# A change to a kernel

A Trainium2 kernel in raw Bass. Each change is traced through the code before it is run; then its result is given, and at the end why.

## The inputs

The reference program's inputs, by name, type and shape:

~~~text
r_dense_features: float32 [512, 128]
ids: int32 [512, 26]
tbl_0: float32 [1000, 128]
tbl_1: float32 [12500, 128]
tbl_2: float32 [1250, 128]
tbl_3: float32 [1000, 128]
tbl_4: float32 [1000, 128]
tbl_5: float32 [1000, 128]
tbl_6: float32 [125000, 128]
tbl_7: float32 [1000, 128]
tbl_8: float32 [1250, 128]
tbl_9: float32 [12500, 128]
tbl_10: float32 [1250, 128]
tbl_11: float32 [1000, 128]
tbl_12: float32 [12500, 128]
tbl_13: float32 [12500, 128]
tbl_14: float32 [12500, 128]
tbl_15: float32 [1000, 128]
tbl_16: float32 [12500, 128]
tbl_17: float32 [1000, 128]
tbl_18: float32 [1000, 128]
tbl_19: float32 [1000, 128]
tbl_20: float32 [12500, 128]
tbl_21: float32 [1000, 128]
tbl_22: float32 [1250, 128]
tbl_23: float32 [1250, 128]
tbl_24: float32 [1250, 128]
tbl_25: float32 [1250, 128]
W_top1: float32 [607, 512]
b_top1: float32 [512]
W_top2: float32 [512, 256]
b_top2: float32 [256]
W_top3: float32 [256, 1]
~~~

## The kernel

This version passes the check below.

~~~python
from contextlib import ExitStack
import concourse.bass as bass
from concourse import mybir
BATCH = 512
FEATURES = 26
DIM = 128
TILE = 128
TILES = BATCH // TILE
HIDDEN1 = 512
HIDDEN2 = 256
SLOT_PITCH = 32
ONEHOT_TABLES = [0, 3, 4, 5, 7, 11, 15]
ONEHOT_ROWS = 1000
ACT_CHUNKS = 1
SLOTS = FEATURES + 1
GATHERED_TABLES = [f for f in range(FEATURES) if f not in ONEHOT_TABLES]
N_ONEHOT = len(ONEHOT_TABLES)
N_GATHERED = len(GATHERED_TABLES)
DENSE_SLOT = N_ONEHOT
FIRST_GATHERED_SLOT = N_ONEHOT + 1
SLOT_FEATURE = ONEHOT_TABLES + [FEATURES] + GATHERED_TABLES
COLUMNS = SLOTS - 1
PAIR_CHUNKS = -(-COLUMNS // 4)
FOLDED_CHUNKS = [2, 4, 5, 6]
FOLDED_WEIGHTS = {2: PAIR_CHUNKS, 4: 4, 5: 5, 6: PAIR_CHUNKS + 1}
WEIGHT_CHUNKS = PAIR_CHUNKS + 2
def place_of(f, k):
    if k < 8:
        return 64 + 16 * (k % 4) + 2 * f + k // 4, PAIR_CHUNKS - 1
    if k < 16:
        return 32 * (k % 4) + 2 * f + k // 4 - 2, 2
    return 32 * (k % 4) + f, k // 4
def dlrm_tower(nc, gather_ids, onehot_ids, onehot_biases, tables, dense_t, w_pairs, w_dense_a, w_dense_b,
               b1, w2, b2, w3, identity, out):
    F32, I32 = mybir.dt.float32, mybir.dt.int32
    F16, F32R = mybir.dt.float16, mybir.dt.float32r
    ALU, ACT = mybir.AluOpType, mybir.ActivationFunctionType
    ROW_CHUNKS = -(-ONEHOT_ROWS // 128)
    DVE_CHUNKS = ROW_CHUNKS - ACT_CHUNKS
    LAST_ROWS = ONEHOT_ROWS - 128 * (ROW_CHUNKS - 1)
    UPPER_BITS = -(1 << 12)
    BATCH_T = 4
    BATCHES = -(-N_GATHERED // BATCH_T)
    BATCH_SIZE = [min(BATCH_T, N_GATHERED - BATCH_T * b) for b in range(BATCHES)]
    GROUP = 4
    DOT_ROWS = (GROUP - 1) * SLOT_PITCH + COLUMNS
    PHASE = 8
    PHASES = TILE // GROUP // PHASE
    FOLDED_TILES = TILES - 1
    WARMING = 64
    CHUNKS1 = HIDDEN1 // 128
    CHUNKS2 = HIDDEN2 // 128
    ctx = ExitStack()
    with ctx:
        def sb(name, shape, dt=F32):
            return ctx.enter_context(nc.sbuf_tensor(name, shape, dt))
        def pb(name, shape):
            return ctx.enter_context(nc.psum_tensor(name, shape, F32))
        def sem(name):
            return ctx.enter_context(nc.semaphore(name))
        gather_idx = sb("gather_idx", [128, TILES, N_GATHERED], I32)
        rows = sb("rows", [128, 2, N_GATHERED, DIM])
        embT = sb("embT", [128, BATCH, SLOT_PITCH])
        pairs = sb("pairs", [128, 2, PAIR_CHUNKS, TILE])
        ident = sb("ident", [128, 128])
        ids_i = sb("ids_i", [128, 2, BATCH], I32)
        ids_h = sb("ids_h", [128, 2, BATCH], F16)
        bias = sb("bias", [128, 2 + ACT_CHUNKS])
        distance = sb("distance", [128, BATCH], F16)
        zeros = sb("zeros", [128, 128], F16)
        table = sb("table", [128, 2, ROW_CHUNKS, DIM])
        masked = sb("masked", [128, 2, ROW_CHUNKS, DIM], I32)
        high = sb("high", [128, 2, ROW_CHUNKS, DIM], F32R)
        low = sb("low", [128, 2, ROW_CHUNKS, DIM], F32R)
        onehot = sb("onehot", [128, 2, ROW_CHUNKS, BATCH], F32R)
        denseT = sb("denseT", [128, BATCH])
        wp = sb("wp", [128, WEIGHT_CHUNKS, HIDDEN1])
        wda = sb("wda", [128, HIDDEN1])
        wdb = sb("wdb", [128, HIDDEN1])
        w2s = sb("w2s", [128, CHUNKS1, HIDDEN2])
        w3s = sb("w3s", [128, CHUNKS2])
        b1s = sb("b1s", [128, CHUNKS1])
        b2s = sb("b2s", [128, CHUNKS2])
        h1 = sb("h1", [128, CHUNKS1, TILE])
        h2 = sb("h2", [128, CHUNKS2, TILE])
        y = sb("y", [1, BATCH])
        turned = [pb(f"turned{i}", [128, BATCH_T, TILE]) for i in range(2)]
        dots = [pb(f"dots{i}", [128, PHASE, 128]) for i in range(2)]
        mlp = [pb(f"mlp{i}", [128, 512]) for i in range(2)]
        selected = [dots[i][:, 0:4, :].rearrange("p a b -> p (a b)") for i in range(2)]
        spread = nc.dram_tensor("spread", (FOLDED_TILES, 2, 128, 2 * TILE), F32, kind="Internal").ap()
        gather_ids_loaded = sem("gather_ids_loaded")
        ident_loaded = sem("ident_loaded")
        bias_loaded = sem("bias_loaded")
        onehot_ids_loaded = [sem(f"onehot_ids_loaded{i}") for i in range(2)]
        table_loaded = [sem(f"table_loaded{i}") for i in range(2)]
        mlp_loaded = sem("mlp_loaded")
        dense_loaded = sem("dense_loaded")
        gathered = [[sem(f"gathered{i}_{b}") for b in range(BATCHES)] for i in range(2)]
        zeros_ready = sem("zeros_ready")
        pad_zeroed = sem("pad_zeroed")
        ids_relative = sem("ids_relative")
        high_ready = sem("high_ready")
        masked_ready = sem("masked_ready")
        low_ready = sem("low_ready")
        onehot_ready = [sem("onehot_ready_act"), sem("onehot_ready_dve")]
        distance_ready = sem("distance_ready")
        table_selected = sem("table_selected")
        table_placed = sem("table_placed")
        slots_ready = sem("slots_ready")
        weights_added = sem("weights_added")
        transposed = sem("transposed")
        batch_placed = [sem("batch_placed_act"), sem("batch_placed_dve")]
        pairs_zeroed = sem("pairs_zeroed")
        dots_done = sem("dots_done")
        dots_copied = [sem("dots_copied_act"), sem("dots_copied_dve")]
        spread_written = sem("spread_written")
        folded = [sem(f"folded{i}") for i in range(2)]
        layer1_done = sem("layer1_done")
        h1_ready = [sem("h1_ready_act"), sem("h1_ready_dve")]
        layer2_done = sem("layer2_done")
        h2_ready = [sem("h2_ready_act"), sem("h2_ready_dve")]
        layer3_done = sem("layer3_done")
        y_ready = sem("y_ready")
        stored = sem("stored")
        PROLOGUE = []
        for i in range(max(N_ONEHOT, BATCHES)):
            if i < N_ONEHOT:
                PROLOGUE.append(("table", 0, i))
            if i < BATCHES:
                PROLOGUE.append(("batch", 0, i))
        def steps(text):
            names = {"D": "dots", "B": "batch", "P": "layer1_dense", "L": "layer1", "M": "layer2", "Y": "layer3"}
            return [(names[w[0]], *map(int, w[1:].split("."))) for w in text.split()]
        STEPS = PROLOGUE + steps("""
            B1.0 B1.1 B1.2 D0.0 D0.1 D0.2 D0.3 B1.3 B1.4 P0.0
            D1.0 D1.1 B2.0 D1.2 D1.3 B2.1 L0.0 B2.2 M0.0 B2.3 Y0.0 B2.4 P1.0
            D2.0 D2.1 B3.0 D2.2 D2.3 L1.0 B3.1 M1.0 B3.2 Y1.0 P2.0 B3.3 L2.0 B3.4
            D3.0 M2.0 D3.1 D3.2 Y2.0 D3.3 P3.0 L3.0 M3.0 Y3.0""")
        def dots_no(t, i):
            return t * PHASES + i
        def batch_no(t, b):
            return t * BATCHES + b
        def batch_placer(n):
            return 0 if n < BATCHES else n % 2
        def placed_by(engine, n):
            return sum(batch_placer(b) == engine for b in range(n))
        MLP_LOADS = [(wda[:, :], w_dense_a), (wdb[:, :], w_dense_b), (b1s[:, :], b1), (b2s[:, :], b2),
                     (w3s[:, :], w3), (w2s[:, :, :], w2)]
        MLP_LOADS += [(wp[:, c, :], w_pairs[:, c, :]) for c in range(WEIGHT_CHUNKS)]
        MLP_LOADED = 16 * len(MLP_LOADS)
        FOLDS = 2
        block = ctx.enter_context(nc.Block())
        @block.sync
        def _(sp):
            sp.dma_start(gather_idx[:, :, :], gather_ids).then_inc(gather_ids_loaded, 16)
            full = 128 * (ROW_CHUNKS - 1)
            for i in range(N_ONEHOT):
                if i >= 2:
                    sp.wait_ge(ids_relative, i - 1)
                sp.dma_start(ids_i[:, i % 2, :], onehot_ids[i:i + 1, :].broadcast_to([128, BATCH])
                             ).then_inc(onehot_ids_loaded[i % 2], 16)
                if i == 0:
                    sp.dma_start(bias[:, :], onehot_biases).then_inc(bias_loaded, 16)
                if i >= 2:
                    sp.wait_ge(low_ready, i - 1)
                sp.dma_start(table[:, i % 2, 0:ROW_CHUNKS - 1, :],
                             tables[ONEHOT_TABLES[i]][0:full, :].rearrange("(c p) d -> p c d", p=128)
                             ).then_inc(table_loaded[i % 2], 16)
                if i == 0:
                    sp.wait_ge(pad_zeroed, 1)
                sp.dma_start(table[0:LAST_ROWS, i % 2, ROW_CHUNKS - 1, :],
                             tables[ONEHOT_TABLES[i]][full:ONEHOT_ROWS, :]).then_inc(table_loaded[i % 2], 16)
                if i == 0:
                    sp.dma_start(ident[:, :], identity).then_inc(ident_loaded, 16)
                if i == 1:
                    sp.dma_start(denseT[:, :], dense_t).then_inc(dense_loaded, 16)
            for dst, src in MLP_LOADS:
                sp.dma_start(dst, src).then_inc(mlp_loaded, 16)
            for t in range(FOLDED_TILES):
                for engine in range(2):
                    sp.wait_ge(dots_copied[engine], dots_no(t + 1, 0))
                sp.dma_start(spread[t].rearrange("h p x -> p h x"),
                             pairs[:, t % 2, 0:4, :].rearrange("p (h c) s -> p h (c s)", h=2)
                             ).then_inc(spread_written, 16)
                sp.wait_ge(spread_written, 16 * (t + 1))
                sp.dma_start(pairs[64:128, t % 2, PAIR_CHUNKS - 1, :],
                             spread[t, 0].rearrange("(r i) (c s) -> r (i c) s", r=4, c=2)[:, 0:16, :]
                             ).then_inc(folded[t % 2], 16)
                sp.dma_start(pairs[:, t % 2, 2, :],
                             spread[t, 1].rearrange("(r i) (c s) -> r (i c) s", r=4, c=2)[:, 0:32, :]
                             ).then_inc(folded[t % 2], 16)
            sp.wait_ge(y_ready, TILES)
            sp.dma_start(out, y[0:1, :]).then_inc(stored, 16)
            sp.wait_ge(stored, 16)
        @block.gpsimd
        def _(pool):
            nc.gpsimd.memset(embT[:, :, SLOTS:SLOT_PITCH], 0.0).then_inc(slots_ready, 1)
            pool.wait_ge(gather_ids_loaded, 16)
            for t in range(TILES):
                for n in range(N_GATHERED):
                    b = n // BATCH_T
                    if t >= 2 and n % BATCH_T == 0:
                        pool.wait_ge(transposed, batch_no(t - 2, b) + 1)
                    pool.indirect_dma_start(
                        out=rows[:, t % 2, n, :], out_offset=None, in_=tables[GATHERED_TABLES[n]][:, :],
                        in_offset=bass.IndirectOffsetOnAxis(ap=gather_idx[:, t, n:n + 1], axis=0),
                    ).then_inc(gathered[t % 2][b], 16)
        def place_batch(eng, copy, engine, t, b):
            eng.wait_ge(transposed, batch_no(t, b) + 1)
            n, s = BATCH_SIZE[b], FIRST_GATHERED_SLOT + BATCH_T * b
            bank = turned[batch_no(t, b) % 2]
            copy(embT[:, t * TILE:(t + 1) * TILE, s:s + n].rearrange("p b s -> p s b"),
                 bank[:, 0:n, :]).then_inc(batch_placed[engine], 1)
        def copy_dots(eng, copy, engine, t, i):
            n = dots_no(t, i)
            eng.wait_ge(dots_done, n + 1)
            if n == 0:
                eng.wait_ge(pairs_zeroed, 1)
            if t >= 2 and i == 0:
                eng.wait_ge(layer1_done, t - 1)
            for j in (2 * engine, 2 * engine + 1):
                height = 32 if j < GROUP - 1 else COLUMNS
                block_of_j = dots[n % 2][32 * j:32 * j + height, :, COLUMNS * j:COLUMNS * (j + 1)]
                for r in range(4):
                    chunks = -(-(COLUMNS - r) // 4)
                    s0 = i * PHASE * GROUP + j
                    last = copy(
                        pairs[32 * r:32 * r + height, t % 2, 0:chunks, s0:s0 + (PHASE - 1) * GROUP + 1:GROUP]
                        .rearrange("p c g -> p g c"),
                        block_of_j[:, :, r::4])
            last.then_inc(dots_copied[engine], 1)
        @block.scalar
        def _(act):
            def copy(dst, src):
                return nc.scalar.copy(dst, src)
            def relate_ids(i):
                act.wait_ge(onehot_ids_loaded[i % 2], 16 * (i // 2 + 1))
                if i >= 2:
                    act.wait_ge(onehot_ready[1], DVE_CHUNKS * (i - 1))
                nc.scalar.activation(ids_h[:, i % 2, :], ids_i[:, i % 2, :], ACT.Identity,
                                     bias=bias[:, 0:1]).then_inc(ids_relative, 1)
            def make_onehot(i):
                act.wait_ge(ids_relative, i + 1)
                if i >= 2:
                    act.wait_ge(table_selected, i - 1)
                for n in range(ACT_CHUNKS):
                    m = i * ACT_CHUNKS + n
                    if m >= 1:
                        act.wait_ge(onehot_ready[0], m)
                    nc.scalar.activation(distance[:, :], ids_h[:, i % 2, :], ACT.Abs,
                                         bias=bias[:, 2 + n:3 + n]).then_inc(distance_ready, 1)
                    act.wait_ge(distance_ready, m + 1)
                    nc.scalar.activation(onehot[:, i % 2, DVE_CHUNKS + n, :], distance[:, :], ACT.Relu,
                                         bias=bias[:, 1:2], scale=-1.0).then_inc(onehot_ready[0], 1)
            def split_high(i):
                act.wait_ge(masked_ready, i + 1)
                if i >= 2:
                    act.wait_ge(table_selected, i - 1)
                nc.scalar.copy(high[:, i % 2, :, :], masked[:, i % 2, :, :].bitcast(F32)).then_inc(high_ready, 1)
            def step(kind, t, i):
                if kind == "table":
                    act.wait_ge(table_selected, i + 1)
                    nc.scalar.copy(embT[:, :, i], selected[i % 2][:, :]).then_inc(table_placed, 1)
                elif kind == "batch" and batch_placer(batch_no(t, i)) == 0:
                    place_batch(act, copy, 0, t, i)
                elif kind == "dots":
                    copy_dots(act, copy, 0, t, i)
                elif kind == "layer1":
                    if t == 0:
                        act.wait_ge(mlp_loaded, MLP_LOADED)
                    act.wait_ge(layer1_done, t + 1)
                    for m in range(2):
                        last = nc.scalar.activation(h1[:, m, :], mlp[0][:, m * TILE:(m + 1) * TILE], ACT.Relu,
                                                    bias=b1s[:, m:m + 1])
                    last.then_inc(h1_ready[0], 1)
                elif kind == "layer2":
                    act.wait_ge(layer2_done, t + 1)
                    nc.scalar.activation(h2[:, 0, :], mlp[0][:, 0:TILE], ACT.Relu,
                                         bias=b2s[:, 0:1]).then_inc(h2_ready[0], 1)
            act.wait_ge(bias_loaded, 16)
            relate_ids(0)
            done = 0
            for i in range(N_ONEHOT):
                split_high(i)
                make_onehot(i)
                if i + 1 < N_ONEHOT:
                    relate_ids(i + 1)
                if i:
                    step(*PROLOGUE[done])
                    step(*PROLOGUE[done + 1])
                    done += 2
            for s in STEPS[done:]:
                step(*s)
        @block.vector
        def _(dve):
            def copy(dst, src):
                return nc.vector.tensor_copy(dst, src)
            def make_onehot(i):
                if i >= 2:
                    dve.wait_ge(table_selected, i - 1)
                dve.wait_ge(ids_relative, i + 1)
                for c in range(DVE_CHUNKS):
                    nc.vector.tensor_scalar(onehot[:, i % 2, c, :], ids_h[:, i % 2, :], float(128 * c),
                                            None, ALU.is_equal).then_inc(onehot_ready[1], 1)
            def mask_table(i):
                dve.wait_ge(table_loaded[i % 2], 32 * (i // 2 + 1))
                if i >= 2:
                    dve.wait_ge(high_ready, i - 1)
                nc.vector.tensor_scalar(masked[:, i % 2, :, :], table[:, i % 2, :, :].bitcast(I32), UPPER_BITS,
                                        None, ALU.bitwise_and).then_inc(masked_ready, 1)
            def split_low(i):
                dve.wait_ge(masked_ready, i + 1)
                if i >= 2:
                    dve.wait_ge(table_selected, i - 1)
                nc.vector.tensor_tensor(low[:, i % 2, :, :], table[:, i % 2, :, :],
                                        masked[:, i % 2, :, :].bitcast(F32), ALU.subtract).then_inc(low_ready, 1)
            def step(kind, t, i):
                if kind == "batch" and batch_placer(batch_no(t, i)) == 1:
                    place_batch(dve, copy, 1, t, i)
                elif kind == "dots":
                    copy_dots(dve, copy, 1, t, i)
                elif kind == "layer1":
                    dve.wait_ge(layer1_done, t + 1)
                    if t == 0:
                        dve.wait_ge(mlp_loaded, MLP_LOADED)
                    for m in range(2, 4):
                        last = nc.vector.tensor_scalar(h1[:, m, :], mlp[1][:, (m - 2) * TILE:(m - 1) * TILE],
                                                       b1s[:, m:m + 1], 0.0, ALU.add, ALU.max)
                    last.then_inc(h1_ready[1], 1)
                elif kind == "layer2":
                    dve.wait_ge(layer2_done, t + 1)
                    nc.vector.tensor_scalar(h2[:, 1, :], mlp[1][:, 0:TILE], b2s[:, 1:2], 0.0,
                                            ALU.add, ALU.max).then_inc(h2_ready[1], 1)
                elif kind == "layer3":
                    dve.wait_ge(layer3_done, t + 1)
                    nc.vector.tensor_copy(y[0:1, t * TILE:(t + 1) * TILE], mlp[0][0:1, 256:256 + TILE]
                                          ).then_inc(y_ready, 1)
            nc.vector.memset(zeros[:, :], 0.0).then_inc(zeros_ready, 1)
            nc.vector.memset(table[:, :, ROW_CHUNKS - 1, :], 0.0).then_inc(pad_zeroed, 1)
            nc.vector.memset(pairs[:, :, :, :], 0.0).then_inc(pairs_zeroed, 1)
            for i in range(N_ONEHOT):
                mask_table(i)
                split_low(i)
                make_onehot(i)
            dve.wait_ge(dense_loaded, 16)
            nc.vector.tensor_copy(embT[:, :, DENSE_SLOT], denseT[:, :]).then_inc(slots_ready, 1)
            dve.wait_ge(mlp_loaded, MLP_LOADED)
            nc.vector.tensor_tensor(wda[:, :], wda[:, :], wdb[:, :], ALU.add).then_inc(weights_added, 1)
            for s in STEPS:
                step(*s)
        @block.tensor
        def _(pe):
            def cols(m):
                return slice(128 * m, 128 * (m + 1))
            def hidden(m):
                return mlp[m // 2][:, (m % 2) * TILE:(m % 2 + 1) * TILE]
            def step(kind, t, i):
                if kind == "table":
                    if i >= 2:
                        pe.wait_ge(table_placed, i - 1)
                    for c in range(ROW_CHUNKS):
                        if c < DVE_CHUNKS:
                            pe.wait_ge(onehot_ready[1], i * DVE_CHUNKS + c + 1)
                        else:
                            pe.wait_ge(onehot_ready[0], i * ACT_CHUNKS + c - DVE_CHUNKS + 1)
                        for part, ready in ((high, high_ready), (low, low_ready)):
                            if c == 0:
                                pe.wait_ge(ready, i + 1)
                            last = nc.tensor.matmul(selected[i % 2][:, :], part[:, i % 2, c, :], onehot[:, i % 2, c, :],
                                                    start=(part is high and c == 0),
                                                    stop=(part is low and c == ROW_CHUNKS - 1))
                    last.then_inc(table_selected, 1)
                elif kind == "batch":
                    n = batch_no(t, i)
                    if n == 0:
                        pe.wait_ge(ident_loaded, 16)
                    pe.wait_ge(gathered[t % 2][i], 16 * BATCH_SIZE[i] * (t // 2 + 1))
                    if n >= 2:
                        placer = batch_placer(n - 2)
                        pe.wait_ge(batch_placed[placer], placed_by(placer, n - 1))
                    for m in range(BATCH_SIZE[i]):
                        last = nc.tensor.transpose(turned[n % 2][:, m, :], rows[:, t % 2, BATCH_T * i + m, :],
                                                   ident[:, :])
                    last.then_inc(transposed, 1)
                elif kind == "dots":
                    n = dots_no(t, i)
                    if i == 0:
                        for engine in range(2):
                            pe.wait_ge(batch_placed[engine], placed_by(engine, batch_no(t + 1, 0)))
                    if n == 0:
                        pe.wait_ge(table_placed, N_ONEHOT)
                        pe.wait_ge(slots_ready, 2)
                    if n >= 2:
                        for engine in range(2):
                            pe.wait_ge(dots_copied[engine], n - 1)
                    for g in range(PHASE):
                        s = t * TILE + (i * PHASE + g) * GROUP
                        last = nc.tensor.matmul(dots[n % 2][0:DOT_ROWS, g, 0:GROUP * COLUMNS],
                                                embT[:, s:s + GROUP, :].rearrange("p s k -> p (s k)")[:, 0:DOT_ROWS],
                                                embT[:, s:s + GROUP, 1:SLOTS], start=True, stop=True)
                    last.then_inc(dots_done, 1)
                elif kind == "layer1_dense":
                    if t == 0:
                        pe.wait_ge(mlp_loaded, MLP_LOADED)
                        pe.wait_ge(weights_added, 1)
                    if t >= 1:
                        pe.wait_ge(y_ready, t)
                    for m in range(CHUNKS1):
                        nc.tensor.matmul(hidden(m), wda[:, cols(m)], denseT[:, t * TILE:(t + 1) * TILE],
                                         start=(m % 2 == 0), stop=False, skip_group_check=True)
                elif kind == "layer1":
                    for engine in range(2):
                        pe.wait_ge(dots_copied[engine], dots_no(t + 1, 0))
                    if t < FOLDED_TILES:
                        pe.wait_ge(folded[t % 2], (t // 2 + 1) * FOLDS * 16)
                        chunks = [(FOLDED_WEIGHTS[c], c) for c in FOLDED_CHUNKS]
                    else:
                        chunks = [(c, c) for c in range(PAIR_CHUNKS)]
                    for m in range(CHUNKS1):
                        for w, c in chunks:
                            last = nc.tensor.matmul(hidden(m), wp[:, w, cols(m)], pairs[:, t % 2, c, :],
                                                    start=False, stop=(c == PAIR_CHUNKS - 1), skip_group_check=True)
                    last.then_inc(layer1_done, 1)
                elif kind == "layer2":
                    for engine in range(2):
                        pe.wait_ge(h1_ready[engine], t + 1)
                    for m in range(CHUNKS2):
                        for c in range(CHUNKS1):
                            last = nc.tensor.matmul(mlp[m][:, 0:TILE], w2s[:, c, 128 * m:128 * (m + 1)],
                                                    h1[:, c, :], start=(c == 0), stop=(c == CHUNKS1 - 1))
                    last.then_inc(layer2_done, 1)
                elif kind == "layer3":
                    for engine in range(2):
                        pe.wait_ge(h2_ready[engine], t + 1)
                    for c in range(CHUNKS2):
                        last = nc.tensor.matmul(mlp[0][0:1, 256:256 + TILE], w3s[:, c:c + 1], h2[:, c, :],
                                                start=(c == 0), stop=(c == CHUNKS2 - 1))
                    last.then_inc(layer3_done, 1)
            pe.wait_ge(zeros_ready, 1)
            for _ in range(WARMING):
                nc.tensor.matmul(mlp[0][:, 0:128], zeros[:, :], zeros[:, :], start=True, stop=True)
            for s in STEPS:
                step(*s)
def pair_row(a, b):
    a, b = min(a, b), max(a, b)
    if b == FEATURES:
        return DIM + a
    return DIM + FEATURES + a * (2 * FEATURES - a - 1) // 2 + b - a - 1
def kernel(**inputs):
    import numpy as np
    import concourse.bacc as bacc
    from concourse.bass_utils import run_bass_kernel_spmd
    ids = np.asarray(inputs["ids"])
    w1 = np.asarray(inputs["W_top1"])
    place = np.full((128, WEIGHT_CHUNKS), w1.shape[0])
    for k in range(COLUMNS):
        for f in range(k + 1):
            row = pair_row(SLOT_FEATURE[f], SLOT_FEATURE[k + 1])
            place[32 * (k % 4) + f, k // 4] = row
            partition, chunk = place_of(f, k)
            place[partition, FOLDED_WEIGHTS[chunk]] = row
    padded = np.concatenate([w1, np.zeros((1, HIDDEN1), w1.dtype)])
    arrays = {
        "gather_ids": ids[:, GATHERED_TABLES].reshape(TILES, TILE, N_GATHERED).transpose(1, 0, 2),
        "onehot_ids": ids[:, ONEHOT_TABLES].T,
        "onehot_biases": np.stack([-np.arange(128), np.ones(128)] + [
            np.full(128, -128 * (-(-ONEHOT_ROWS // 128) - ACT_CHUNKS + n)) for n in range(ACT_CHUNKS)
        ], axis=1).astype(np.float32),
        "dense_t": np.asarray(inputs["r_dense_features"]).T,
        "w_pairs": padded[place],
        "w_dense_a": w1[0:DIM],
        "w_dense_b": w1[w1.shape[0] - DIM:],
        "b1": np.asarray(inputs["b_top1"]).reshape(-1, 128).T,
        "w2": np.asarray(inputs["W_top2"]).reshape(-1, 128, HIDDEN2).transpose(1, 0, 2),
        "b2": np.asarray(inputs["b_top2"]).reshape(-1, 128).T,
        "w3": np.asarray(inputs["W_top3"]).reshape(-1, 128).T,
        "identity": np.eye(128, dtype=np.float32),
    }
    arrays |= {f"tbl_{f}": np.asarray(inputs[f"tbl_{f}"]) for f in range(FEATURES)}
    arrays = {n: np.ascontiguousarray(a) for n, a in arrays.items()}
    nc = bacc.Bacc("TRN2", target_bir_lowering=False, num_devices=1)
    aps = {n: nc.dram_tensor(n, a.shape, mybir.dt.from_np(a.dtype), kind="ExternalInput").ap()
           for n, a in arrays.items()}
    out = nc.dram_tensor("out", (1, BATCH), mybir.dt.float32, kind="ExternalOutput").ap()
    dlrm_tower(nc, aps["gather_ids"], aps["onehot_ids"], aps["onehot_biases"],
               [aps[f"tbl_{f}"] for f in range(FEATURES)], aps["dense_t"], aps["w_pairs"], aps["w_dense_a"],
               aps["w_dense_b"], aps["b1"], aps["w2"], aps["b2"], aps["w3"], aps["identity"], out)
    r = run_bass_kernel_spmd(nc, [arrays], core_ids=[0])
    return r.results[0]["out"].reshape(BATCH, 1)
~~~

## The check

Each version is built for the chip and then run in the instruction-level simulator with its race detector on. The run must end, and the outputs must be finite and agree with the reference within bounds. A version can fail by a data race, a semaphore race, a deadlock, NaN or inf, wrong values, a read of memory that it has not written, or a refusal by the build. The simulator fills memory that was never written with NaN and refuses most reads of bytes that still belong to an earlier tile.

## Change 1, to the kernel above

~~~diff
--- before.py
+++ after.py
@@ -133,10 +133,10 @@
             names = {"D": "dots", "B": "batch", "P": "layer1_dense", "L": "layer1", "M": "layer2", "Y": "layer3"}
             return [(names[w[0]], *map(int, w[1:].split("."))) for w in text.split()]
         STEPS = PROLOGUE + steps("""
-            B1.0 B1.1 B1.2 D0.0 D0.1 D0.2 D0.3 B1.3 B1.4 P0.0
-            D1.0 D1.1 B2.0 D1.2 D1.3 B2.1 L0.0 B2.2 M0.0 B2.3 Y0.0 B2.4 P1.0
-            D2.0 D2.1 B3.0 D2.2 D2.3 L1.0 B3.1 M1.0 B3.2 Y1.0 P2.0 B3.3 L2.0 B3.4
-            D3.0 M2.0 D3.1 D3.2 Y2.0 D3.3 P3.0 L3.0 M3.0 Y3.0""")
+            B1.0 B1.1 D0.0 D0.1 D0.2 D0.3 B1.2 B1.3 B1.4 P0.0
+            D1.0 D1.1 B2.0 D1.2 D1.3 B2.1 L0.0 M0.0 B2.2 Y0.0 B2.3 B2.4 P1.0
+            D2.0 D2.1 B3.0 D2.2 D2.3 L1.0 M1.0 B3.1 Y1.0 B3.2 P2.0 L2.0 B3.3 M2.0 B3.4 Y2.0
+            D3.0 D3.1 D3.2 D3.3 P3.0 L3.0 M3.0 Y3.0""")
         def dots_no(t, i):
             return t * PHASES + i
         def batch_no(t, b):
@@ -206,6 +206,8 @@
                         out=rows[:, t % 2, n, :], out_offset=None, in_=tables[GATHERED_TABLES[n]][:, :],
                         in_offset=bass.IndirectOffsetOnAxis(ap=gather_idx[:, t, n:n + 1], axis=0),
                     ).then_inc(gathered[t % 2][b], 16)
+        def hidden(m):
+            return mlp[m % 2][:, (m // 2) * TILE:(m // 2 + 1) * TILE]
         def place_batch(eng, copy, engine, t, b):
             eng.wait_ge(transposed, batch_no(t, b) + 1)
             n, s = BATCH_SIZE[b], FIRST_GATHERED_SLOT + BATCH_T * b
@@ -218,7 +220,7 @@
             if n == 0:
                 eng.wait_ge(pairs_zeroed, 1)
             if t >= 2 and i == 0:
-                eng.wait_ge(layer1_done, t - 1)
+                eng.wait_ge(layer1_done, CHUNKS1 * (t - 1))
             for j in (2 * engine, 2 * engine + 1):
                 height = 32 if j < GROUP - 1 else COLUMNS
                 block_of_j = dots[n % 2][32 * j:32 * j + height, :, COLUMNS * j:COLUMNS * (j + 1)]
@@ -269,13 +271,12 @@
                 elif kind == "layer1":
                     if t == 0:
                         act.wait_ge(mlp_loaded, MLP_LOADED)
-                    act.wait_ge(layer1_done, t + 1)
-                    for m in range(2):
-                        last = nc.scalar.activation(h1[:, m, :], mlp[0][:, m * TILE:(m + 1) * TILE], ACT.Relu,
-                                                    bias=b1s[:, m:m + 1])
-                    last.then_inc(h1_ready[0], 1)
+                    for m in (0, 2):
+                        act.wait_ge(layer1_done, CHUNKS1 * t + m + 1)
+                        nc.scalar.activation(h1[:, m, :], hidden(m), ACT.Relu,
+                                             bias=b1s[:, m:m + 1]).then_inc(h1_ready[0], 1)
                 elif kind == "layer2":
-                    act.wait_ge(layer2_done, t + 1)
+                    act.wait_ge(layer2_done, CHUNKS2 * t + 1)
                     nc.scalar.activation(h2[:, 0, :], mlp[0][:, 0:TILE], ACT.Relu,
                                          bias=b2s[:, 0:1]).then_inc(h2_ready[0], 1)
             act.wait_ge(bias_loaded, 16)
@@ -321,15 +322,14 @@
                 elif kind == "dots":
                     copy_dots(dve, copy, 1, t, i)
                 elif kind == "layer1":
-                    dve.wait_ge(layer1_done, t + 1)
                     if t == 0:
                         dve.wait_ge(mlp_loaded, MLP_LOADED)
-                    for m in range(2, 4):
-                        last = nc.vector.tensor_scalar(h1[:, m, :], mlp[1][:, (m - 2) * TILE:(m - 1) * TILE],
-                                                       b1s[:, m:m + 1], 0.0, ALU.add, ALU.max)
-                    last.then_inc(h1_ready[1], 1)
+                    for m in (1, 3):
+                        dve.wait_ge(layer1_done, CHUNKS1 * t + m + 1)
+                        nc.vector.tensor_scalar(h1[:, m, :], hidden(m), b1s[:, m:m + 1], 0.0,
+                                                ALU.add, ALU.max).then_inc(h1_ready[1], 1)
                 elif kind == "layer2":
-                    dve.wait_ge(layer2_done, t + 1)
+                    dve.wait_ge(layer2_done, CHUNKS2 * (t + 1))
                     nc.vector.tensor_scalar(h2[:, 1, :], mlp[1][:, 0:TILE], b2s[:, 1:2], 0.0,
                                             ALU.add, ALU.max).then_inc(h2_ready[1], 1)
                 elif kind == "layer3":
@@ -353,8 +353,6 @@
         def _(pe):
             def cols(m):
                 return slice(128 * m, 128 * (m + 1))
-            def hidden(m):
-                return mlp[m // 2][:, (m % 2) * TILE:(m % 2 + 1) * TILE]
             def step(kind, t, i):
                 if kind == "table":
                     if i >= 2:
@@ -408,7 +406,7 @@
                         pe.wait_ge(y_ready, t)
                     for m in range(CHUNKS1):
                         nc.tensor.matmul(hidden(m), wda[:, cols(m)], denseT[:, t * TILE:(t + 1) * TILE],
-                                         start=(m % 2 == 0), stop=False, skip_group_check=True)
+                                         start=(m < 2), stop=False, skip_group_check=True)
                 elif kind == "layer1":
                     for engine in range(2):
                         pe.wait_ge(dots_copied[engine], dots_no(t + 1, 0))
@@ -421,19 +419,19 @@
                         for w, c in chunks:
                             last = nc.tensor.matmul(hidden(m), wp[:, w, cols(m)], pairs[:, t % 2, c, :],
                                                     start=False, stop=(c == PAIR_CHUNKS - 1), skip_group_check=True)
-                    last.then_inc(layer1_done, 1)
+                        last.then_inc(layer1_done, 1)
                 elif kind == "layer2":
-                    for engine in range(2):
-                        pe.wait_ge(h1_ready[engine], t + 1)
+                    pe.wait_ge(h1_ready[0], 2 * t + 2)
                     for m in range(CHUNKS2):
                         for c in range(CHUNKS1):
+                            if m == 0 and c % 2 == 1:
+                                pe.wait_ge(h1_ready[1], 2 * t + 1 + c // 2)
                             last = nc.tensor.matmul(mlp[m][:, 0:TILE], w2s[:, c, 128 * m:128 * (m + 1)],
                                                     h1[:, c, :], start=(c == 0), stop=(c == CHUNKS1 - 1))
-                    last.then_inc(layer2_done, 1)
+                        last.then_inc(layer2_done, 1)
                 elif kind == "layer3":
-                    for engine in range(2):
-                        pe.wait_ge(h2_ready[engine], t + 1)
                     for c in range(CHUNKS2):
+                        pe.wait_ge(h2_ready[c], t + 1)
                         last = nc.tensor.matmul(mlp[0][0:1, 256:256 + TILE], w3s[:, c:c + 1], h2[:, c, :],
                                                 start=(c == 0), stop=(c == CHUNKS2 - 1))
                     last.then_inc(layer3_done, 1)
~~~

### Trace

1. The diff, hunk by hunk.
- STEPS: the order of B, D, L, M, Y and P changes for ACT, DVE and PE.
- `hidden` moves to the outer scope. Chunk m now sits in `mlp[m % 2]`, columns `(m // 2) * 128` onward.
- `copy_dots`: the `layer1_done` threshold becomes `CHUNKS1 * (t - 1)`.
- ACT layer1: m = 0, 2, with one wait and one `h1_ready[0]` increment each. ACT layer2 waits for `CHUNKS2 * t + 1`.
- DVE layer1: m = 1, 3. DVE layer2 waits for `CHUNKS2 * (t + 1)`.
- PE: the old `hidden` goes; P has `start=(m < 2)`; L and M increment per m; M and Y have split waits.

2. Names and shapes. `hidden` reads `mlp` and `TILE`, both defined earlier, and the ACT, DVE and PE bodies close over it. `CHUNKS1` and `CHUNKS2` are function locals. hidden(0) = `mlp[0][:, 0:128]`, hidden(1) = `mlp[1][:, 0:128]`, hidden(2) = `mlp[0][:, 128:256]`, hidden(3) = `mlp[1][:, 128:256]`. Each `mlp` tensor is 512 fp32, 2 KiB, one bank. ACT and DVE keep the operand kinds they had.

3. Does the new step order create a cycle? ACT, DVE and PE walk the same list.
- D0.0 needs batches 0 to 4, all from the prologue (`placed_by(0, 5)` = 5).
- B1.2 is n = 7 and waits for n = 5, placed by DVE: `placed_by(1, 6)` = 1, and B1.0 precedes it.
- D1.0 needs batches through 9, and B1.4 precedes it. D2.0 follows B2.4, and D3.0 follows B3.4.
- P1 waits for `y_ready` 1 after Y0; P2 follows Y1; P3 follows Y2.
- L2.0 needs `dots_copied` 12, which D2.3 gives, and `folded[0]` 64, which SP issues after the same copies.
- The gathers for t = 2 wait for transposes of tile 0, and those for t = 3 for tile 1, both earlier in the list.
Every wait has its producer earlier.

4. Thresholds. L increments four times per tile. At t = 0 ACT waits for 1 and 3, DVE for 2 and 4; at t = 3 ACT waits for 13 and 15, DVE for 14 and 16. `copy_dots` at t = 2 waits for 4 (all of L0) and at t = 3 for 8. M increments twice: ACT waits for 2t+1, DVE for 2t+2. `h1_ready` gains 2 per engine per tile; PE waits for `h1_ready[0]` at 2t+2 and for `h1_ready[1]` at 2t+1 (c = 1) and 2t+2 (c = 3). Each semaphore has one incrementing engine, so the counts are not ambiguous.

5. Could h1 or h2 be overwritten early? ACT writes `h1[:, 0, :]` of t+1 after `layer1_done` 4(t+1)+1. That matmul follows M of t on PE, and the Trainium skill's TensorE page states that matmuls start and complete in program order. h2 is covered likewise, because M of t+1 follows Y of t. In M, chunk 0 and chunk 2 of h1 are covered by the ACT wait, chunks 1 and 3 by the DVE waits taken in the m = 0 pass; the m = 1 pass runs later on the same queue.

6. Accumulation bits. P issues m = 0 with start in bank `mlp[0]`, m = 1 with start in `mlp[1]`, then m = 2 and 3 without start. The Trainium skill's PSUM page says that a start clears the bits of the whole bank over the quadrants written, and a later matmul overwrites where bits are clear. So hidden(2) and hidden(3) overwrite the old data, and L adds to it. With `start=(m % 2 == 0)` retained, this mapping would have been wrong; the new condition matches it.

7. Does M clear or overwrite anything unread? M's m = 0 starts in `mlp[0]` after `h1_ready[0]` reaches 2t+2, so ACT has read both of its chunks. M's m = 1 starts in `mlp[1]` after both DVE increments. ACT then reads `mlp[0]` while PE writes `mlp[1]`: different banks. Y begins in `mlp[0]` after `pe.wait_ge(h2_ready[c], t + 1)` with c = 0, so ACT is finished there; DVE may still read `mlp[1]`. P of t+1 waits for `y_ready`, which DVE issues after its h2 read and its y read. These places are guarded.

8. The remaining place is inside L. PE runs m = 0, 1, 2, 3 with no wait between them. After m = 0, `layer1_done` = 4t+1 releases ACT, which reads `mlp[0][:, 0:128]`. PE writes hidden(1) in the other bank, then hidden(2) in `mlp[0][:, 128:256]`. Is PE's first m = 2 matmul held until ACT has read hidden(0)? The only waits in L are `dots_copied` and `folded`, both before the m loop. `h1_ready[0]` is not awaited until M. So nothing orders that ACT read against the PE write. All four quadrants are touched by both.

9. The same holds in `mlp[1]`: DVE reads hidden(1) after 4t+2, while PE goes through m = 2 and on to hidden(3) in that bank. The old code had one increment after m = 3, so no reader entered either bank during L. The columns are disjoint, so no byte is shared and no value is lost by overwriting. The Trainium skill's PSUM page, however, makes the hazard bank × quadrant, disjoint columns included, and calls for a semaphore by bank.

10. How close in time do they come? For t < 3 four matmuls of m = 1 separate the release from the first hidden(2) write; at t = 3 there are seven. An ACT read of 128 columns from PSUM is about (172 + 128)/1.2 = 250 ns. The four matmuls may last longer than that, especially in fp32, so actual overlap is unlikely unless the reader arrives late. Before L0, DVE has B2.1 (n = 11) to place, a copy of 512 columns, which may delay it, though L0 also waits for the folds. A detector that looks only at overlap in time may stay silent; one that asks for an ordering reports it at t = 0.

11. Weighing. Order, counts, bits and buffer reuse all hold, and disjoint columns make wrong values improbable in a byte-accurate run. The one open pair is PE's hidden(2) write against ACT's hidden(0) read in `mlp[0]`, repeated for hidden(3) and hidden(1), unordered on every tile and first met in L0.0. The forecast is a PSUM bank race, with real doubt because the intervening chunk separates the accesses in time.

Verdict before the run: it fails with a data race (chance of passing: 42 in 100).

### Result

The version failed with a data race.

~~~text
PsumBankConflict: PSUM bank conflict (core 0): Activation READ(mlp0) and the earlier PE WRITE(mlp0) both use PSUM bank 6, partitions 0-31, and nothing orders them: the earlier instruction is PE instruction #302 and engine Activation is only synchronized with PE instructions through #294.
Prior Instruction I-1385 :  PE Matmult out=[dt.float32@mlp0_set+128:[[512, 128], [1, 128]]] in=[dt.float32@pairs_set+768:[[1792, 128], [1, 128]], dt.float32@wp_set+4352:[[4608, 128], [1, 128]]] start_tensor_calc=False stop_tensor_calc=True tile_size=(128, 128) tile_position=(0, 0)  update:S[layer1_done]++1
Current Instruction I-551 : ACT Activation wait:S[layer1_done]>=1 out=[dt.float32@h1_set:[[512, 128], [1, 128]]] in=[dt.float32@mlp0_set:[[512, 128], [1, 128]], dt.float32@b1s_set:[[4, 128], [1, 1]], 1, 0] func=ActivationFunctionType.Relu  update:S[h1_ready_act]++1
~~~

## Trying a fix

Steps 8 and 9 found it. I-1385, PE #302, is tile 0's last hidden(2) matmul (`mlp0_set+128`). I-551 reads hidden(0) in bank 6 after `layer1_done>=1`, ordered only through #294. Chunks 2 and 3 must each wait for their bank's first read.

~~~diff
--- before.py
+++ after.py
@@ -417,4 +417,6 @@
                         chunks = [(c, c) for c in range(PAIR_CHUNKS)]
                     for m in range(CHUNKS1):
+                        if m >= 2:
+                            pe.wait_ge(h1_ready[m % 2], 2 * t + 1)
                         for w, c in chunks:
                             last = nc.tensor.matmul(hidden(m), wp[:, w, cols(m)], pairs[:, t % 2, c, :],
~~~

The first `h1_ready` increment of each tile now stands between the reads of hidden(0) and hidden(1) and the writes of hidden(2) and hidden(3). Both readers need only chunks 0 and 1 by then, so no cycle forms, and the later increment follows the counted one on its engine. Later bank uses already have waits. The remaining risk is a complaint about reading a finished chunk while its bank's other group is open. Chance of passing: 90 in 100.

The patched version passed the check.

The run confirms that the patched version is free of the reported conflict under the check, though it was not run on a chip. The patch cures the fault and keeps the change's bank layout and increments per chunk. It gives up the overlap of chunks 2 and 3 with the first read in their bank. "must each wait" is too strong: with this layout, each reader could instead wait until both chunks of its bank are written before it reads the first. The wait for m = 3 was not tested alone.

## Why change 1 failed

The deciding rule is the one cited in step 9: two engines are kept apart by PSUM bank × quadrant, even on disjoint columns. Before the change, the single `layer1_done` increment after m = 3 protected these lines, since no reader entered either bank during layer1.

By that page, a chip raises `PSUM_COLLISION` and the read can return wrong data if the accesses overlap; whether they overlap here is not run.

The trace in hindsight. Steps 8 and 9 decided it. Recounted, `placed_by(1, 6)` = 1, the 12 and 64 for L2.0, and thresholds 13 to 16 at t = 3 all hold. The sum (172 + 128)/1.2 = 250 ns is right as arithmetic, but as the length of this read it is low: it leaves out the `[128,1]` operand `bias=b1s[:, m:m + 1]`, and such an operand adds about 93 ns to an ACTIVATE.

Step 10 was a guess about timing. Its doubt whether the detector needs overlap in time is settled as far as the message goes: it objects that "nothing orders them". Step 9's second pair, hidden(1) read against hidden(3) write in `mlp[1]`, is not named in the message. The patched version orders it by the same line, with `h1_ready[1]`.

To carry over. When a completion increment is split so that readers start earlier, list the producer's later writes by PSUM bank and quadrant, not by column, and look for a wait that either holds each one back until the released reader has finished, or holds the reader back until that write is done.
